# A change to a kernel

A Trainium2 kernel in Tile. Each change is traced through the code before it is run; then its result is given, and at the end why.

## The inputs

From the reference program:

~~~python
kernel_name = 'mk_conv_attn_hybrid_d2_conv_nhwc384_2615e8'
~~~

The reference program's inputs, by name, type and shape:

~~~text
x: float32 [4, 32, 32, 384]
L0_conv_w_q: float32 [384, 384]
L0_conv_b_q: float32 [384]
L0_conv_w_off0: float32 [3, 3, 64, 384]
L0_conv_b_off0: float32 [384]
L0_conv_ln_g: float32 [384]
L0_conv_ln_b: float32 [384]
L0_conv_w_offp: float32 [64, 2]
L0_conv_w_k: float32 [384, 384]
L0_conv_b_k: float32 [384]
L0_conv_w_v: float32 [384, 384]
L0_conv_b_v: float32 [384]
L0_conv_w_out: float32 [384, 384]
L0_conv_b_out: float32 [384]
L0_conv_rpe: float32 [63, 63, 6]
L1_attn_qkv_w: float32 [384, 1152]
L1_attn_qkv_b: float32 [1152]
L1_attn_proj_w: float32 [384, 384]
L1_attn_proj_b: float32 [384]
L1_attn_lambda_k1: float32 [12, 32]
L1_attn_lambda_v1: float32 [12, 32]
L1_attn_lambda_k2: float32 [12, 32]
L1_attn_lambda_v2: float32 [12, 32]
L1_ffn_gate_w: float32 [384, 4]
L1_ffn_gate_b: float32 [4]
L1_ffn_w1: float32 [4, 384, 1536]
L1_ffn_b1: float32 [4, 1536]
L1_ffn_w2: float32 [4, 1536, 384]
L1_ffn_b2: float32 [4, 384]
~~~

## The kernel

This version passes the check below. Parts that the changes do not touch are left out, as marked.

~~~python
import math
from contextlib import ExitStack
import numpy as np
import concourse.bass as bass
import concourse.tile as tile
from concourse import mybir
from concourse.masks import make_identity
from concourse._compat import with_exitstack
F32 = mybir.dt.float32
I32 = mybir.dt.int32
AF = mybir.ActivationFunctionType
ALU = mybir.AluOpType
# ... lines 13 to 16 left out
B, HI, WI, NC = 4, 32, 32, 384
N = HI * WI
NB = N // P
CK = NC // P
G, GC = 6, 64
# ... lines 22 to 30 left out
E_N, HID = 4, 1536
HC = HID // P
CAP = N * B + 512
# ... lines 34 to 40 left out
class Plan:
# ... lines 42 to 45 left out
    def step(self, name, engine, cost, rank, run, needs=(), takes=(), gives=(), lag=0.0, after=0.0):
        own = name[:-1] if isinstance(name, tuple) else name
        takes, gives = ([t if isinstance(t, tuple) else (t, own) for t in g] for g in (takes, gives))
        self.steps.append((name, engine, cost, rank, run, list(needs), takes, gives, lag, after))
    def chain(self, name, parts, costs, more):
        name = name if isinstance(name, tuple) else (name,)
        last = []
        for i, (engine, cost, rank) in enumerate(costs):
            kw = dict(more.get(i, {}))
            needs = kw.pop("needs", []) + last
            last = [name + (i,)]
            self.step(last[0], engine, cost, rank, lambda: next(parts), needs, **kw)
    def emit(self, begin):
        never = 1e9
        free = dict(begin)
        left = {e: sorted((s for s in self.steps if s[1] == e), key=lambda s: s[3]) for e in begin}
        done, held, back = {}, {b: [] for b in self.bufs}, {}
        order = []
        while any(left.values()):
            best, at = None, never
            for e, steps in left.items():
                for s in steps:
                    t = max([free[e], s[9]] + [done.get(n, never) for n in s[5]])
                    for b, _ in s[6]:
                        i = len(held[b]) - self.bufs[b]
                        if i >= 0:
                            t = max(t, back.get((b, held[b][i]), never))
                    if t < at - 1e-6:
                        best, at = s, t
            name, e, cost, _, run, _, takes, gives, lag, _ = best
            left[e].remove(best)
            free[e] = at + cost
            done[name] = free[e] + lag + self.LAG
            for b, key in takes:
                held[b].append(key)
            for got in gives:
                back[got] = done[name]
            order.append((at, len(order), run, name, e, free[e]))
        order.sort(key=lambda o: o[:2])
        for o in order:
            o[2]()
        return order
# ... lines 88 to 100 left out
):
# ... lines 102 to 112 left out
    BK, BV, BQ, BO = CK, 2 * CK, 3 * CK, 4 * CK
# ... lines 114 to 118 left out
    bw = [ab.tile([P, NB, G, 4], F32, tag=f"bw{b}", name=f"bw{b}") for b in range(B)]
# ... lines 120 to 127 left out
    widx = [ab.tile([P, NB, G], I32, tag=f"widx{b}", name=f"widx{b}") for b in range(B)]
    q_d = [dram.tile([CK, P, N], F32, tag=f"q_d{b}", name=f"q_d{b}") for b in range(B)]
    k_d = [dram.tile([CK, P, N], F32, tag=f"k_d{b}", name=f"k_d{b}") for b in range(B)]
    v_d = [dram.tile([N, NC], F32, tag=f"v_d{b}", name=f"v_d{b}") for b in range(B)]
    img = [dram.tile([G * NPIX, 2 * GC], F32, tag=f"img{b}", name=f"img{b}") for b in range(B)]
    x1_d = [dram.tile([N, NC], F32, tag=f"x1_d{b}", name=f"x1_d{b}") for b in range(B)]
    tables = [dram.tile([2 * F_N * U_N, WIN], F32, tag=f"table{g}", name=f"table{g}") for g in range(G // 2)]
    tn_d = dram.tile([B * N, NC], F32, tag="tn_d", name="tn_d")
# ... lines 136 to 152 left out
    early = early_ctx.enter_context(tc.tile_pool(name="early", bufs=1))
    xT0 = early.tile([P, CK, N], F32, tag="xT0", name="xT0")
    x0 = early.tile([P, NB, NC], F32, tag="x0", name="xr0")
    qkvw = early.tile([P, CK, 3 * NC], F32, tag="qkvw", name="qkvw")
    bkv = early.tile([P, 2 * NC], F32, tag="bkv", name="bkv")
    wk, wv = qkvw[:, :, 0:NC], qkvw[:, :, NC : 2 * NC]
    shifts = [
        [ab.tile([P, CK], F32, tag=f"{n}{b}", name=f"{n}{b}") for n in ("gs", "gt")] for b in range(B)
    ]
    xss = {}
    def turn(pt, b, f, c):
        for j in range(4):
            nc.tensor.transpose(
                pt[:, j * P : (j + 1) * P], xss[b, f][:, j, c * P : (c + 1) * P], ident
            )
    def turn_copy(pt, b, f, c):
        sc, sh_ = shifts[b]
        nc.scalar.activation(
            xT0[:, c, f * 512 : (f + 1) * 512], pt, AF.Identity,
            scale=sc[:, c : c + 1], bias=sh_[:, c : c + 1],
        )
# ... lines 174 to 184 left out
    def keys_store(kt, b, f, c):
        nc.sync.dma_start(k_d[b][c][:, f * 512 : (f + 1) * 512], kt)
    def values_of(ps, f, k4):
        for cc in range(CK):
            nc.tensor.matmul(
                ps[:, :NC],
                xT0[:, cc, f * 512 + k4 * P : f * 512 + (k4 + 1) * P],
                wv[:, cc, :],
                start=(cc == 0),
                stop=(cc == CK - 1),
            )
    def values_copy(ps, k4):
        nc.scalar.copy(qkvw[:, k4 % 3, 2 * NC : 3 * NC], ps[:, :NC])
    def values_store(b, f, k4):
        k = 4 * f + k4
        nc.sync.dma_start(v_d[b][k * P : (k + 1) * P, :], qkvw[:, k4 % 3, 2 * NC : 3 * NC])
    with tc.tile_pool(name="a_w", bufs=1) as aw, tc.tile_pool(name="a_1", bufs=1) as a1, tc.tile_pool(
        name="a_2", bufs=2
    ) as a2, tc.tile_pool(name="a_3", bufs=2) as a3, tc.tile_pool(name="a_s", bufs=2) as asm, tc.tile_pool(
# ... lines 204 to 206 left out
    ) as ptr, tc.tile_pool(name="a_st", bufs=1, space=PSUM) as pst:
        by_hand = ExitStack()
        by_hand.enter_context(
            tc.manual_schedule(
                engines={
                    mybir.EngineType.PE, mybir.EngineType.Activation, mybir.EngineType.DVE,
                    mybir.EngineType.SP, mybir.EngineType.Pool,
# ... lines 214 to 216 left out
        K4 = NB // 2
        plan = Plan(tr=3, mm=2, cv=2, st=1, xin=3, xT=2, oT=2, o=2, pr=1, ga=4, xs00=1, xs01=1, xs10=1, xs11=1, xsT0=1, xsT1=1, kt=5, mv=3, off=3, w=3, pidx=5, w4=5, vt0=1, vt1=1, vt2=1, sh=1)
        step = plan.step
# ... lines 220 to 228 left out
        blank = a1.tile([P, K4, NC], F32, tag="pr", name="blank")
# ... lines 230 to 233 left out
        nc.gpsimd.memset(blank[:, :, 1], float(2 * B * N))
# ... lines 235 to 242 left out
        for at, src, n in (
# ... lines 244 to 247 left out
        ):
            nc.scalar.dma_start(rows[at : at + n, :], src.rearrange("(a p) -> a p", p=P))
# ... lines 250 to 267 left out
        step("wq", "SP", 3.0, 1, load(wq, chunks(w_q)))
        w_taps = w_off0.rearrange("i j c d -> c (i j) d")
        for g in range(G):
            r0 = (g % 2) * GC
            step(
                ("wc", g), "SP", 1.5, 3,
                load(wc[r0 : r0 + GC, :, g // 2, :], w_taps[:, :, g * GC : (g + 1) * GC]),
            )
        step("wk", "SP", 2.8, 6, load(wk, chunks(w_k)))
        step("wv", "SP", 2.8, 6, load(wv, chunks(w_v)))
# ... lines 278 to 287 left out
        step("small", "Pool", 14.0, 0, small_loads)
        step("parts", "DVE", 1.0, 5, small_parts, ["small"])
# ... lines 290 to 335 left out
        plan.chain(
            "grp", group_columns(), [("PE", 0.6, -3), ("DVE", 0.3, -3)], {0: {"takes": ["tr"]}, 1: {"gives": ["tr"]}}
        )
        plan.chain(
            "u", half_pixels(), [("PE", 0.8, 4.5), ("DVE", 0.4, 4), ("DVE", 2.0, 9)],
            {0: {"takes": ["mm"], "after": 9.0}, 1: {"gives": ["mm"]}},
        )
        plan.chain(
            "cols", columns(), [("PE", 0.4, 4), ("DVE", 0.4, 4), ("Pool", 1.5, 9)],
            {0: {"takes": ["tr"], "after": 11.0}, 1: {"gives": ["tr"]}},
# ... lines 346 to 370 left out
        for g in range(G // 2):
            for i, j0 in enumerate(range(0, WIN, 5)):
                plan.chain(
                    ("sh", g, i), shifted(g, j0),
                    [("PE", 1.0, 200 + g), ("DVE" if g == 0 and i % 2 else "ACT", 1.05, 200 + g)],
                    {
                        0: {"takes": ["tr"] + ([("sh", g)] if i == 0 else []), "needs": [("u", 2)] + ([("sh", g, 0, 0)] if i else [])},
                        1: {"gives": ["tr"]},
                    },
                )
            for hh in range(2):
                step(
                    ("table", g, hh), "SP", 4.5, 25, (lambda g=g, hh=hh: store_table(g, hh)),
                    [("sh", g, i, 1) for i in range(7)], gives=[("sh", g)] if hh else [], lag=3.0,
                )
        xin = {}
        def load_image(b, f):
            xin[b, f] = t = a2.tile([P, K4, NC], F32, tag="xin", bufs=3, name=f"x{b}_{f}")
# ... lines 389 to 399 left out
        for b in range(B):
            for f in range(2):
                step(
                    ("x", b, f), "SP", 3.3, (0, 2, 10, 14)[b], (lambda b=b, f=f: load_image(b, f)),
                    takes=[("xin", (b, f))], lag=1.6,
                )
            for i in range(2 * G):
                step(
                    ("rec", b, i), "SP", 1.5, (4, 9, 13, 17)[b], (lambda b=b, i=i: load_records(b, i)),
                    lag=4.0,
# ... lines 410 to 441 left out
        def group_norm(b):
# ... lines 443 to 462 left out
            a = asm.tile([32, 1], F32, tag="ga_", name=f"ga{b}")
# ... lines 464 to 493 left out
            for e in range(2):
                at = 0 if e == 0 else HI
                nc.sync.dma_start(iv[:, at, :, e, :], bc(edge[:, :], 1, WP))
# ... lines 497 to 548 left out
        def convolved(b, f, c):
            at = places["cv"] = 1 - places.get("cv", 1)
            ps = [t[:, at, :] for t in pcv_s]
# ... lines 552 to 566 left out
            for s in range(2):
                at = BO + 2 * c + s
                oT = a2.tile([P, 256], F32, tag="oT", bufs=4, name=f"oT{b}_{f}_{c}_{s}")
                nc.scalar.activation(oT, ps[s], AF.Identity, bias=cols[:, at : at + 1])
                oTs.append(oT)
            yield
            if (b, f) not in os_:
                os_[b, f] = a2.tile([P, K4, NC], F32, tag="o", name=f"o{b}_{f}")
# ... lines 575 to 591 left out
        def offsets(b, k0, n):
            f, q0 = divmod(k0, K4)
            o = os_[b, f][:, q0 : q0 + n, :]
            blocks = slice(k0, k0 + n)
            def small(tag, *dims, dt=F32, bufs=3):
                t = asm.tile([P, K4, *dims], dt, tag=tag, bufs=bufs, name=f"{tag}{b}_{k0}")
                return t[:, :n]
            mv = small("omv", 2)
            for k in range(n):
                st = asm.tile([P, 6], F32, tag="bn", name=f"obn{b}_{k0 + k}")
# ... lines 602 to 625 left out
            for t_ in range(2):
                pr = a1.tile([P, K4, NC], F32, tag="pr", name=f"pr{b}_{t_}_{k0}")[:, :n]
# ... lines 628 to 634 left out
                nc.vector.tensor_reduce(
                    off[:, :, :, t_], pr.rearrange("p k (g c) -> p k g c", c=GC), AX.X, ALU.add
# ... lines 637 to 658 left out
            pidx = small("pidx", G, dt=I32, bufs=5)
            nc.vector.tensor_tensor(pidx, ad, bc(base[:, 0, :], 1, n), ALU.add)
            pidxs.update({(b, k0 + k): pidx[:, k] for k in range(n)})
# ... lines 662 to 673 left out
            w4s.update({(b, k0 + k): w4[:, k] for k in range(n)})
# ... lines 675 to 681 left out
            for t_, at in ((1, 0), (0, 2)):
                nc.vector.tensor_scalar(
                    bw[b][:, blocks, :, at], s[:, :, :, t_], -1.0, 1.0, ALU.mult, ALU.add
                )
                nc.vector.tensor_copy(bw[b][:, blocks, :, at + 1], s[:, :, :, t_])
# ... lines 687 to 694 left out
        xss.update({
            (b, f): (spare, x0)[b % 2][:, 4 * f : 4 * f + 4, :] for b in range(B) for f in range(2)
        })
        def fetch(b, k):
            ga = a3.tile([P, G, 2, 2 * GC], F32, tag="ga", bufs=4, name=f"ga{b}_{k}")
            for g in range(G):
                nc.gpsimd.indirect_dma_start(
                    out=ga[:, g].rearrange("p s c -> p (s c)"),
# ... lines 703 to 708 left out
            gas[b, k] = ga
        def sampled(b, k):
            f, k4 = divmod(k, 4)
            ga = gas.pop((b, k))
            v = ga.rearrange("p g s (e c) -> p (g s e) c", c=GC)
# ... lines 714 to 717 left out
            nc.vector.tensor_tensor(d, ga[:, :, 0, :], ga[:, :, 1, :], ALU.add)
            nc.vector.tensor_tensor(
                xss[b, f][:, k4, :].rearrange("p (g c) -> p g c", c=GC),
                d[:, :, :GC], d[:, :, GC:], ALU.add,
            )
        def turned(b, f, c):
            pt = ptr.tile([P, 512], F32, tag="tr", name=f"pt_xs{b}_{c}_{f}")
            turn(pt, b, f, c)
            yield
            turn_copy(pt, b, f, c)
            yield
        def keys(b, f, c):
# ... lines 730 to 735 left out
            keys_store(kt, b, f, c)
            yield
        def values_(b, f, k4):
            ps = pmm.tile([P, 512], F32, tag="mm", name=f"psv{b}_{f}_{k4}")
            values_of(ps, f, k4)
            yield
            values_copy(ps, k4)
            yield
            values_store(b, f, k4)
            yield
        every = range(CK)
        for b in range(B):
            q_at, c_at, x_at = QUERIES[b], CONV[b], KEYS[b]
            before = QUERIES[b - 1] if b else 0
            for f in range(2):
                for c in every:
                    plan.chain(
                        ("T", b, f, c), channels(b, f, c),
                        [("PE", 0.65, before + 6.0 + f), ("ACT", 0.65, 3), ("DVE", 0.72, 3)],
                        {
                            0: {
                                "takes": ["tr"] + ([("xT", (b, f))] if c == 0 else []),
                                "gives": [("xin", (b, f))] if c == CK - 1 else [], "needs": [("x", b, f)] + ([("T", b, f, 0, 0)] if c else []),
                            },
                            1: {"gives": ["tr"]},
                        },
                    )
            plan.chain(
                ("S", b), group_norm(b),
                [
                    ("DVE", 0.35, 2), ("PE", 0.5, -2), ("DVE", 0.2, 1), ("PE", 0.8, -2), ("DVE", 0.65, 1),
                    ("PE", 0.5, -2), ("DVE", 0.15, 1), ("ACT", 1.0, 1), ("DVE", 0.85, 1), ("PE", 1.2, -2),
                    ("DVE", 0.35, 1), ("ACT", 1.8, 1), ("ACT", 2.2, 1), ("PE", 0.75, 0), ("DVE", 0.6, 4 if b else 2),
                    ("SP", 1.0, 4 if b else 1), ("SP", 8.0, 4 if b else 1),
                ],
                {
                    0: {"needs": [("T", b, f, c, 2) for f in range(2) for c in every] + [("grp", 1)]},
                    15: {"lag": 2.5}, 16: {"lag": 3.0},
                    **{i: {"takes": [("st", (b, i))]} for i in (1, 3, 5, 9, 13)},
                    **{i + 1: {"gives": [("st", (b, i))]} for i in (1, 3, 5, 9, 13)},
                },
            )
            for c in every if b == 0 else ():
                plan.chain(
                    ("H", c), next_row(c), [("PE", 0.5, -9), ("ACT", 0.3, 1)],
                    {
                        0: {"takes": ["mm"], "needs": [("S", 0, 12), "wq"]},
                        1: {"gives": ["mm"], "needs": [("cols", 1)]},
                    },
                )
            for f in range(2):
                for c in every:
                    plan.chain(
                        ("Q", b, f, c), queries(b, f, c),
                        [("PE", 2.8, q_at + f if b or f else -10), ("ACT", 1.4, 2), ("SP", 1.2, 5)],
                        {
                            0: {
                                "takes": ["mm"], "gives": [("xT", (b, f))] if c == CK - 1 else [],
                                "needs": [("S", b, 11 + f), "wq"] + ([("H", 2, 0)] if b == 0 and f else []),
                            },
                            1: {
                                "takes": ["kt"], "gives": ["mm"],
                                "needs": [("cols", 1)]
                                + ([("C", b - 1, g, c, 0) for g in range(2)] if b else []),
                            },
                            2: {"gives": ["kt"], "lag": 2.5},
                        },
                    )
            for f in range(2):
                for c in every:
                    plan.chain(
                        ("C", b, f, c), convolved(b, f, c),
                        [
                            ("PE", 4.3, c_at + 10 * f + c if b or f else c - 8), ("ACT", 0.95, 2),
                            ("PE", 0.7, c_at - 5 if b or f else -8), ("ACT", 0.75, 2),
                        ],
                        {
                            0: {
                                "takes": ["cv"],
                                "needs": [("Q", b, g, c, 1) for g in range(2 if b or f else 1)]
                                + ([("H", c, 1)] if b == 0 else []) + [("wc", g) for g in range(G)],
                            },
                            1: {"takes": ["oT"], "gives": ["cv"]},
                            2: {"takes": ["tr"] + ([("o", (b, f))] if c == 0 else []), "gives": ["oT"],
                                "needs": [("C", b, f, 0, 2)] if c else [],
                            },
                            3: {"gives": ["tr"]},
                        },
                    )
# ... lines 825 to 839 stand in the diff
                                "needs": [("C", b, f, c, 3) for c in every] + ["parts"],
                                "takes": [("mv", (b, k0))],
                            },
                            2: {"gives": [("mv", (b, k0))]},
                            7: {"takes": [("pr", (b, k0, 0)), ("off", (b, k0))]},
                            8: {"gives": [("pr", (b, k0, 0))]},
                            9: {
                                "takes": [("pr", (b, k0, 1))], "gives": [("o", (b, f))] if o_done else [],
                                "needs": [("N", b, k0 - n, 9)] if i else [],
                            },
                            10: {"gives": [("pr", (b, k0, 1))]},
                            12: {"gives": [("off", (b, k0))], "takes": [("w", (b, k0)), ("pidx", (b, k0))]},
                            13: {"gives": [("w", (b, k0))], "takes": [("w4", (b, k0))]},
                        },
                    )
                for k in range(4 * f, 4 * f + 4):
                    k0 = k // sizes[0] * sizes[0]
# ... lines 857 to 868 stand in the diff
                if b == B - 1:
                    continue
                for c in every:
                    plan.chain(
                        ("X", b, f, c), turned(b, f, c),
                        [("PE", 0.65, x_at + 10 * f - 1), ("ACT", 0.85, 2)],
                        {
# ... lines 876 to 886 stand in the diff
                        [("PE", 2.8, x_at + 10 * f + (0.5, 1.5, 3.5)[c]), ("ACT", 0.75, 2), ("SP", 1.2, 5)],
                        {
                            0: {"takes": ["mm"], "needs": [("X", b, f, i, 1) for i in every] + ["wk"]},
                            1: {"takes": ["kt"], "gives": ["mm"]}, 2: {"gives": ["kt"], "lag": 2.5},
                        },
                    )
                for k4 in range(4):
                    plan.chain(
                        ("V", b, f, k4), values_(b, f, k4),
                        [("PE", 2.1, x_at + 10 * f + (4.5, 5.5, 7, 8)[k4]), ("ACT", 0.55, 2), ("SP", 0.9, 5)],
                        {
                            0: {
                                "takes": ["mm"], "gives": [(f"xsT{f}", (b, f))] if k4 == 3 else [],
                                "needs": [("X", b, f, i, 1) for i in every] + ["wv"],
                            },
                            1: {"takes": [(f"vt{k4 % 3}", (b, f, k4))], "gives": ["mm"]},
# ... lines 903 to 909 stand in the diff
        for k in range(NB):
            st = small.tile([P, 6], F32, tag="bn", name=f"{name}bn{b}_{k}")
            nc.vector.bn_stats(st, x[:, k, :])
            nc.vector.bn_aggr(mv[:, k, :], st)
        r = rstd_of(small, mv[:, :, 1], 1e-5, [P, NB], f"{name}r{b}")
        for k in range(NB):
            t = pool.tile([P, NC], F32, tag=tag, name=f"{name}{b}_{k}")
            nc.vector.tensor_scalar(
                t, x[:, k, :], mv[:, k, 0:1], r[:, k : k + 1], ALU.subtract, ALU.mult
            )
            yield k, t
    def load_early():
        nc.sync.dma_start(x0, x1_d[0].rearrange("(k p) c -> p k c", p=P))
        nc.sync.dma_start(qkvw, qkv_w.rearrange("(a p) d -> p a d", p=P))
        nc.sync.dma_start(bkv, bc(qkv_b[NC : 3 * NC], 0, P))
    with tc.tile_pool(name="b_w", bufs=1) as bwp, tc.tile_pool(name="b_qkv", bufs=2) as bq, tc.tile_pool(
        name="b_win", bufs=4
    ) as bwin, tc.tile_pool(name="b_t", bufs=4) as bt, tc.tile_pool(name="b_o", bufs=2) as bo_, tc.tile_pool(
        name="b_s", bufs=6
    ) as bS, tc.tile_pool(name="b_m", bufs=2) as bm, tc.tile_pool(name="b_ao", bufs=1) as bao, tc.tile_pool(
        name="b_y", bufs=3
    ) as by, tc.tile_pool(name="b_ps", bufs=1, space=PSUM) as bps:
        wo = bwp.tile([P, CK, NC], F32, tag="wo", name="wo")
        nc.sync.dma_start(wo, w_out.rearrange("(a p) d -> p a d", p=P))
        bo = bwp.tile([P, NC], F32, tag="bo", name="bo")
        nc.sync.dma_start(bo, bc(b_out, 0, P))
        units = [(b, h) for b in range(B) for h in range(G)]
        ao = {}
        heads = {}
        HALF = [slice(e * GC, (e + 1) * GC) for e in range(2)]
        FULL = [slice(f * 512, (f + 1) * 512) for f in range(2)]
        SYNC = mybir.DependencyInfo(mybir.DependencyClass.Sync, mybir.DependencyReason.DATA)
        KP = NB // 2
        NP = KP * len(units)
        def load_qk(u):
            b, h = u
            c, r0 = h // 2, (h % 2) * GC
            q = bq.tile([P, N], F32, tag="q", name=f"q{b}_{h}")
            k = bq.tile([P, NB, GC], F32, tag="k", name=f"k{b}_{h}")
            ks = k_d[b][c][r0 : r0 + GC, :].rearrange("p (a e j) -> p a e j", e=2, j=GC)
            for e in range(2):
                nc.sync.dma_start(q[HALF[e], :], q_d[b][c][r0 : r0 + GC, :])
                nc.sync.dma_start(k[HALF[e]], ks[:, :, 1 - e, :])
            return q, k
        def load_v(i):
            b, h = units[i]
            v = bq.tile([P, NB, GC], F32, tag="v", name=f"v{b}_{h}")
            nc.sync.dma_start(
                v, v_d[b][:, h * GC : (h + 1) * GC].rearrange("(k p) c -> p k c", p=P)
            )
            vs[i] = v
        wins, ts, os_, pss, Ss, turns = {}, {}, {}, {}, {}, {}
        qk, vs, ms, nms, pbss, pos, avs = {}, {}, {}, {}, {}, {}, {}
        def fetch_windows(p):
            if p < NP:
                b, h = units[p // KP]
                for e in range(2):
                    nb = 2 * (p % KP) + e
# ... lines 968 to 986 left out
        def lower(p, e):
            if p < NP:
                tf = ts[p, e].rearrange("p y x -> p (y x)")
                nc.vector.scalar_tensor_tensor(
                    tf, wins.pop((p, e))[:, WIN:], weight(p, e, 1), tf, ALU.mult, ALU.add
# ... lines 992 to 997 left out
        def scores(p, step):
# ... lines 999 to 1001 left out
            if step == 0:
                if kp == 0:
                    qk[i] = load_qk(units[i])
                pss[p] = bps.tile([P, 2, N], F32, tag="s", name=f"ps{p}")
            q, k = qk[i]
            ps = pss[p]
            e, d = 1 - step, step
            made = []
            for f in range(2):
                for r in range(2):
                    made.append(nc.tensor.matmul(
                        ps[HALF[1 - r], e, FULL[f]], k[HALF[r], 2 * kp + e, :], q[HALF[r], FULL[f]],
                        start=(step == 0), stop=(step == 1),
                    ))
                for r in range(2):
                    made.append(nc.tensor.matmul(
                        ps[HALF[r], d, FULL[f]], ident[HALF[r], HALF[r]], os_[p, d][HALF[r], FULL[f]],
                        start=(step == 0), stop=(step == 1),
                    ))
            if step == 0:
# ... lines 1022 to 1032 left out
        def right(p):
            if p < NP:
                ps = pss.pop(p)
                st = bS.tile([P, 2, N], F32, tag="S", name=f"S{p}")
                for e in range(2):
                    nc.vector.scalar_tensor_tensor(
                        st[:, e, :].rearrange("p (y x) -> p y x", x=WI),
                        ts.pop((p, e))[:, :, 1:WIN],
# ... lines 1041 to 1047 left out
        def running(p):
            if p < NP:
                i, kp = divmod(p, KP)
                if kp == 1:
                    ms[i] = bm.tile([P, 2, N], F32, tag="m", bufs=1, name=f"m{i}")
# ... lines 1053 to 1056 left out
        def highest(i, part):
            if i >= len(units):
                return
            if part == 0:
                pm = bps.tile([P, NB, P], F32, tag="x", name=f"pm{i}")
                m = ms.pop(i)
# ... lines 1063 to 1065 left out
            else:
                nm = bm.tile([P, NB], F32, tag="nm", name=f"nm{i}")
                nc.vector.tensor_reduce(nm, nms[i], AX.X, ALU.max, negate=True)
                nms[i] = nm
        def spread(i, part):
            if not 0 <= i < len(units):
                return
            if part == 0:
                col = nms.pop(i)
                pb = bps.tile([P, N], F32, tag="x", name=f"pb{i}")
# ... lines 1076 to 1083 left out
            else:
                pbs = bm.tile([P, N], F32, tag="pbs", bufs=1, name=f"pbs{i}")
# ... lines 1086 to 1093 left out
        def values(p, part):
# ... lines 1095 to 1097 left out
            if kp == 0 and part == 0:
                pos[i] = [bps.tile([P, 512], F32, tag=f"o{g}", name=f"po{i}_{g}") for g in range(2)]
            first, last = kp == 0, kp == KP - 1
            for e in range(2):
                for f in range(2):
                    if part == 0:
# ... lines 1104 to 1119 left out
            if part == 1:
# ... lines 1121 to 1131 left out
        state = {}
        def to_queries(i, part):
# ... lines 1134 to 1137 left out
            if part == 0:
                pr = bps.tile([P, 2, 512], F32, tag="x", name=f"pr{i}")
                av = avs.pop(i)
# ... lines 1141 to 1145 left out
                    nc.tensor.matmul(
                        pr[:, 1, 2 * j : 2 * j + 2], av[:, 1, j * P : (j + 1) * P], pick,
                        start=True, stop=True,
                    )
                state["pr"] = pr
            else:
                pr = state.pop("pr")
                ri = bm.tile([P, NB], F32, tag="ri", name=f"ri{i}")
                nc.vector.reciprocal(ri, pr[:, 1, :NB])
                if h % 2 == 0:
                    heads[b] = bao.tile([P, NB, P], F32, tag="at", name=f"at{b}_{h}")
                nc.vector.tensor_tensor(
                    heads[b].rearrange("p (f j) c -> p j f c", f=2)[:, :, :, r0 : r0 + GC],
                    pr[:, 0].rearrange("p (j f c) -> p j f c", f=2, c=GC),
                    bc(ri.rearrange("p (j f) -> p j f", f=2), 3, GC),
                    ALU.mult,
                )
        waiting = []
        def to_channels(i, part):
            if not 0 <= i < len(units) or units[i][1] % 2 == 0:
                return
            b, h = units[i]
            if part == 0:
                pi = bps.tile([P, N], F32, tag="x", name=f"pi{i}")
                for j in range(NB):
                    nc.tensor.transpose(pi[:, j * P : (j + 1) * P], heads[b][:, j, :], ident)
                state["pi"] = pi
            else:
                if h == 1:
                    ao[b] = bao.tile([P, CK, N], F32, tag="ao", bufs=2, name=f"ao{b}")
                at_ = BV + h // 2
                nc.scalar.activation(
                    ao[b][:, h // 2, :], state.pop("pi"), AF.Identity, bias=cols[:, at_ : at_ + 1]
                )
                if h == G - 1:
                    waiting.extend((b, k) for k in range(NB))
        def project(part, py=None):
            if part == 0:
                if not waiting:
                    return
                b, k = waiting.pop(0)
                xk = by.tile([P, NC], F32, tag="xk", bufs=3, name=f"xk{b}_{k}")
                nc.sync.dma_start(xk, xs_in[b, k * P : (k + 1) * P, :])
                if py is None:
                    py = bps.tile([P, 512], F32, tag="x", name=f"y{b}_{k}")
                for c in range(CK):
                    nc.tensor.matmul(
                        py[:, :NC],
                        ao[b][:, c, k * P : (k + 1) * P],
                        wo[:, c, :],
                        start=(c == 0),
                        stop=(c == CK - 1),
                    )
                state["y"] = b, k, xk, py
            elif part == 1 and "y" in state:
                nc.gpsimd.tensor_tensor(state["y"][2], state["y"][2], bo, ALU.add)
            elif part == 2 and "y" in state:
                b, k, xk, py = state.pop("y")
# ... lines 1204 to 1235 stand in the diff
                mybir.EngineType.Pool,
            }
        ):
            load_v(0)
            load_v(1)
            for p in range(2):
                fetch_windows(p)
            for p in range(2):
                for e in range(2):
                    upper(p, e)
                    lower(p, e)
                    if p == 0:
                        left(p, e)
                fetch_windows(p + 2)
            scores(0, 0)
            turn_over(0)
            scores(0, 1)
            for e in range(2):
                left(1, e)
            right(0)
            for g in range(NP + 7):
                i, kp = divmod(g, KP)
                values(g - 5, 0)
                scores(g + 1, 0)
                for e in range(2):
                    upper(g + 2, e)
                if kp == 0:
                    spread(i - 1, 1)
                    for e in range(2):
                        lower(g + 2, e)
                else:
                    running(g)
                    if kp == 2:
# ... lines 1269 to 1275 stand in the diff
                    to_channels(i - 2, 0)
                    to_channels(i - 2, 1)
                minus(g - 4)
                weights_of(g - 4)
                scores(g + 1, 1)
                if kp == 0:
                    out_of(g - 5)
                elif kp == KP - 1:
                    highest(i, 0)
                    highest(i, 1)
                    spread(i, 0)
# ... lines 1287 to 1293 stand in the diff
                        lower(g + 2, e)
                    left(g + 2, e)
                fetch_windows(g + 4)
                if kp % 2 == 0:
                    project(1)
                right(g + 1)
                if g == 15 * KP:
                    load_early()
                if g == NP + 3:
                    for k, t in layer_norm(by, bm, x0, 0, "c_ln", tag="xk"):
                        if k % 4 == 0:
                            pt = bps.tile([P, 4, 512], F32, tag="s", name=f"c_tr0_{k}")
                        for c in range(CK):
                            nc.tensor.transpose(
                                pt[:, k % 4, c * P : (c + 1) * P], t[:, c * P : (c + 1) * P], ident
                            )
                        nc.scalar.copy(
                            xT0[:, :, k * P : (k + 1) * P],
                            pt[:, k % 4, :NC].rearrange("p (c j) -> p c j", c=CK),
                        )
            project(2)
            spots = [("x", 2), ("o0", 1), ("o1", 1)]
            while waiting:
                tag, n = spots.pop(0)
                spots.append((tag, n))
                py = bps.tile([P, n, 512], F32, tag=tag, name=f"y_{tag}_{len(waiting)}")
                for i in range(n):
                    project(0, py[:, i, :])
                    project(1)
                    project(2)
    ab_ctx.close()
    xpool = early_ctx.enter_context(tc.tile_pool(name="x", bufs=1))
    xb = [x0]
    for b in range(1, B):
        t = xpool.tile([P, NB, NC], F32, tag=f"x{b}", name=f"xr{b}")
        xb.append(t)
    cw = early_ctx.enter_context(tc.tile_pool(name="c_w", bufs=1))
    projw = cw.tile([P, CK, NC], F32, tag="projw", name="projw")
    nc.sync.dma_start(projw, proj_w.rearrange("(a p) d -> p a d", p=P))
    bproj = cw.tile([P, NC], F32, tag="bproj", name="bproj")
    nc.sync.dma_start(bproj, bc(proj_b, 0, P))
    gm = cw.tile([P, CK, P], F32, tag="gm", name="gm")
    nc.sync.dma_start(gm, bc(c_gauss, 1, CK))
    lam = []
    for n, (lk, lv) in enumerate(((lam_k1, lam_v1), (lam_k2, lam_v2))):
        lt = []
        for src in (lk, lv):
            t = cw.tile([P, CK, D1], F32, tag=f"lam{len(lt)}", name=f"lam{n}_{len(lt)}")
            for c in range(CK):
                nc.sync.dma_start(t[:, c, :], bc(src[4 * c : 4 * c + 4, :], 1, D1))
            lt.append(t)
        nc.vector.tensor_tensor(lt[0], lt[0], lt[1], ALU.mult)
        s = cw.tile([P, CK], F32, tag=f"lams{n}", name=f"lams{n}")
        nc.vector.tensor_reduce(s, lt[0], AX.X, ALU.add)
        nc.scalar.activation(s, s, AF.Exp)
        lam.append(s)
    lf = cw.tile([P, CK], F32, tag="lf", name="lf")
    nc.vector.tensor_tensor(lf, lam[0], lam[1], ALU.subtract)
    lam_init = 0.8 - 0.6 * math.exp(-0.3 * (2 - 1))
# ... lines 1353 to 1355 left out
    for b in range(1, B):
# ... lines 1357 to 1359 left out
    rt = ctx.enter_context(tc.tile_pool(name="rt", bufs=1, side="right"))
# ... lines 1361 to 1373 left out
    ent = [rt.tile([P, NB, 2, 4], F32, tag=f"ent{b}", name=f"ent{b}") for b in range(B)]
    tok = rt.tile([P, NB], I32, tag="tok", name="tok")
    nc.gpsimd.iota(tok, pattern=[[P, NB]], base=0, channel_multiplier=1)
    for b in range(B):
        for s_ in range(2):
            for j in range(2):
                nc.vector.tensor_scalar(ent[b][:, :, s_, j], tok, float(b * N), None, ALU.add)
            nc.vector.memset(ent[b][:, :, s_, 3], 0.0)
    run = rt.tile([P, E_N], F32, tag="run", name="run")
    at = rt.tile([P, E_N], F32, tag="at", name="at")
    for e in range(E_N):
        nc.gpsimd.memset(run[:, e : e + 1], float(e * CAP))
        nc.gpsimd.memset(at[:, e : e + 1], float(e * CAP))
# ... lines 1387 to 1395 left out
    SP = [mybir.EngineType.SP]
    def fetch(j, pool, small):
# ... lines 1398 to 1400 left out
        e = nc.values_load(
            btab[0:1, i, 0:1], engines=SP, min_val=0, max_val=E_N - 1,
            skip_runtime_bounds_check_because=why,
        )
        r = nc.values_load(
            btab[0:1, i, 1:2], engines=SP, min_val=0, max_val=ROWS - size,
# ... lines 1407 to 1415 left out
        for k in range(size // P):
            nc.gpsimd.indirect_dma_start(
                out=xr[:, k, :],
                out_offset=None,
                in_=tn_d[: (b + 1) * N, :],
# ... lines 1421 to 1435 left out
    def turn(d, i, pool):
        d["xT"] = xT = pool.tile([P, CK, 512], F32, tag="dxT", name=f"d_xT{i}")
        for c in range(CK):
            pt = ltr.tile([P, 512], F32, tag="tr", name=f"e_tr{i}_{c}")
            for k in range(d["size"] // P):
                nc.tensor.transpose(
                    pt[:, k * P : (k + 1) * P], d["xr"][:, k, c * P : (c + 1) * P], ident
                )
            nc.vector.tensor_copy(xT[:, c, : d["size"]], pt[:, : d["size"]])
    ltr = ctx.enter_context(tc.tile_pool(name="l_tr", bufs=2, space=PSUM))
    lmm = ctx.enter_context(tc.tile_pool(name="l_mm", bufs=4, space=PSUM))
# ... lines 1447 to 1449 left out
    ) as cs:
# ... lines 1451 to 1460 left out
        def gate(b):
# ... lines 1462 to 1468 left out
            pl = lmm.tile([P, 512], F32, tag="mm", name=f"pl{b}")
            for f in range(2):
# ... lines 1471 to 1481 left out
                for c in range(CK):
                    for t in range(2):
                        r0 = 32 * (2 * f + t)
                        nc.tensor.matmul(
                            pl[r0 : r0 + 32, :256], gw[:, c, :], tT[:, c, t * 256 : (t + 1) * 256],
                            start=(c == 0), stop=(c == CK - 1),
                        )
                r0 = b * N + f * (N // 2)
                nc.sync.dma_start(tn_d[r0 : r0 + N // 2, :].rearrange("(k p) c -> p k c", p=P), tn)
                yield
            ls = cs.tile([P, 256], F32, tag="ls", bufs=1, name=f"ls{b}")
            nc.scalar.copy(ls, pl[:, :256])
# ... lines 1494 to 1505 left out
            nc.vector.tensor_reduce(mx, sc, AX.X, ALU.max)
            nc.vector.tensor_tensor(sc, sc, bc(mx[:, :], 2, E_N), ALU.subtract)
            nc.scalar.activation(sc, sc, AF.Exp)
            nc.vector.tensor_reduce(mx, sc, AX.X, ALU.add)
# ... lines 1510 to 1519 left out
            nc.vector.tensor_reduce(cnt, gt, AX.X, ALU.add)
# ... lines 1521 to 1523 left out
            nc.vector.tensor_reduce(mx, sc, AX.X, ALU.add)
# ... lines 1525 to 1548 left out
            for s_ in range(2):
# ... lines 1550 to 1552 left out
                nc.vector.tensor_reduce(sl, t, AX.X, ALU.add)
# ... lines 1554 to 1558 left out
                nc.vector.tensor_reduce(ent[b][:, :, s_, 2], t, AX.X, ALU.add)
# ... lines 1560 to 1571 left out
            for ph, size, n in PHASES:
                if ph == b:
# ... lines 1574 to 1576 left out
                    nc.vector.tensor_tensor(a, run[0:1, :], at[0:1, :], ALU.subtract)
# ... lines 1578 to 1594 left out
                    nc.vector.scalar_tensor_tensor(
                        v, pa, float(-size), at[0:1, :], ALU.mult, ALU.add
# ... lines 1597 to 1612 left out
                    if not last:
# ... lines 1614 to 1616 left out
                        nc.vector.scalar_tensor_tensor(
                            at[0:1, :], pa, float(size), at[0:1, :], ALU.mult, ALU.add
                        )
                i0 += n
        state = {}
        def keys(b):
            xT = c1.tile([P, CK, N], F32, tag="xT", name=f"c_xT{b}") if b % 2 else xT0
# ... lines 1624 to 1640 left out
            late = []
            for k in range(NB):
                kv = c2.tile([P, 2 * NC], F32, tag="kv", name=f"kv{b}_{k}")
                for n in range(2):
# ... lines 1645 to 1653 left out
                    nc.vector.tensor_tensor(
                        kv[:, n * NC : (n + 1) * NC], ps[:, :NC], bkv[:, n * NC : (n + 1) * NC], ALU.add
# ... lines 1656 to 1661 left out
                late.append((k, fm))
                if k:
                    product(*late.pop(0))
                yield
            product(*late.pop(0))
            am = c2.tile([P, CK, P], F32, tag="am", name=f"am{b}")
            nc.vector.tensor_tensor(am, pa, gm, ALU.mult)
            state[b] = xT, am
            yield
        def outputs(b):
            xT, am = state.pop(b)
# ... lines 1673 to 1721 left out
        for b in range(B):
            ahead = keys(b + 1) if b + 1 < B else iter(())
            behind = outputs(b)
            left = True
            while left:
                left = False
                for part in (ahead, behind, behind):
                    left = next(part, part) is not part or left
# ... lines 1730 to 1736 left out
    ) as dh:
# ... lines 1738 to 1770 left out
        def second_layer(d, u):
# ... lines 1772 to 1774 left out
            h = d.pop(("h", u))
# ... lines 1776 to 1783 left out
        def rows_so_far(d):
            i, nk = d["j"], d["size"] // P
            d["rows"] = rows = d2p.tile([P, 4, NC], F32, tag="rows", name=f"rows{i}")
            for s_ in range(nk):
                nc.gpsimd.indirect_dma_start(
                    out=rows[:, s_, :],
                    out_offset=None,
                    in_=out_r[: (d["b"] + 1) * N, :],
# ... lines 1792 to 1796 left out
        def to_rows(d):
            i, nk = d["j"], d["size"] // P
            rows, acc = d["rows"], d["acc"]
            for s_ in range(nk):
# ... lines 1801 to 1803 left out
                i_ = nc.gpsimd.indirect_dma_start(
# ... lines 1805 to 1808 left out
                    bounds_check=B * N - 1,
# ... lines 1810 to 1818 left out
        turn(first, 0, d2p)
        for t in range(-2, len(units)):
            if t >= 0:
# ... lines 1822 to 1824 left out
                if u == n - 3 and j + 1 < N_BLK:
                    turn(ds[j + 1], j + 1, d2p)
# ... lines 1827 to 1830 left out
            if t < 0:
                continue
# ... lines 1833 to 1846 left out
def _constants():
    tok = np.arange(N).reshape(NB, P).T
# ... lines 1849 to 1864 left out
def kernel(**inputs):
# ... lines 1866 to 1876 left out
    args.append(nc.dram_tensor("out_0", (B, HI, WI, NC), F32, kind="ExternalOutput").ap())
# ... lines 1878 to 1881 left out
~~~

## The check

Each version is built for the chip and then run in the instruction-level simulator with its race detector on. The run must end, and the outputs must be finite and agree with the reference within bounds. A version can fail by a data race, a semaphore race, a deadlock, NaN or inf, wrong values, a read of memory that it has not written, or a refusal by the build. The simulator fills memory that was never written with NaN and refuses most reads of bytes that still belong to an earlier tile. Tile gives a tile its slot at its first write; tiles of one tag take their slots in the order in which the code first writes them, while other ready work may be reordered; a deadlock over slots is found when the kernel is built.

## Change 1, to the kernel above

~~~diff
--- before.py
+++ after.py
@@ -825,15 +825,15 @@
                 sizes = (K4 // 2, K4 // 2) if b == f == 0 else (K4,)
                 for i, n in enumerate(sizes):
                     k0, r = K4 * f + i * n, n / K4
-                    o_done = i == len(sizes) - 1
+                    o_done, at = i == len(sizes) - 1, 3 + b + 2 * i - (2 if b == f == 0 else 0)
                     plan.chain(
                         ("N", b, k0), offsets(b, k0, n),
                         [
-                            ("DVE", 2.8 * r + 0.2, 3 + b + 0.2 * i), ("ACT", 1.6, 1), ("DVE", 1.2, 3 + b + 0.2 * i), ("ACT", 2.9 * r, 1),
-                            ("DVE", 1.7 * r + 0.1, 3 + b + 0.2 * i), ("DVE", 1.7 * r + 0.1, 3 + b + 0.2 * i), ("ACT", 1.4 * r + 1.4, 1),
-                            ("DVE", 1.7 * r + 0.1, 3 + b + 0.2 * i), ("DVE", 1.7 * r + 0.1, 3 + b + 0.2 * i),
-                            ("DVE", 1.7 * r + 0.1, 3 + b + 0.2 * i), ("DVE", 1.7 * r + 0.1, 3 + b + 0.2 * i), ("ACT", 1.6, 1),
-                            ("DVE", 2.2, 2), ("DVE", 1.5, 2.5 + b), ("DVE", 2.8, 7 + b),
+                            ("DVE", 2.8 * r + 0.2, at), ("ACT", 1.6, 1 + i), ("DVE", 1.2, at), ("ACT", 2.9 * r, 1 + i),
+                            ("DVE", 1.7 * r + 0.1, at), ("DVE", 1.7 * r + 0.1, at), ("ACT", 1.4 * r + 1.4, 1 + i),
+                            ("DVE", 1.7 * r + 0.1, at), ("DVE", 1.7 * r + 0.1, at),
+                            ("DVE", 1.7 * r + 0.1, at), ("DVE", 1.7 * r + 0.1, at), ("ACT", 1.6, 1 + i),
+                            ("DVE", 2.2, 2 + i), ("DVE", 1.5, 2.5 + b), ("DVE", 2.8, 7 + b),
                         ],
                         {
                             0: {
@@ -857,12 +857,15 @@
                     done = (k + 1) % sizes[0] == 0
                     step(
                         ("G", b, k), "Pool", 8.6, 1 + b + 0.01 * k, (lambda b=b, k=k: fetch(b, k)),
-                        [("N", b, k0, 12), ("S", b, 16)] + [("rec", b, i) for i in range(2 * G)],
-                        takes=[("ga", (b, k))], gives=[("pidx", (b, k0))] if done else [], lag=2.6,
-                    )
+                        [("N", b, k0, 12), ("S", b, 16)] + [("rec", b, i) for i in range(2 * G)]
+                        + [("G", b - 1, i) for i in range(NB) if b]
+                        + [("G", b, i) for i in range(k0) if b == B - 2],
+                        takes=[("ga", (b, k))], gives=[("pidx", (b, k0))] if done else [],
+                    )
+                    step(("L", b, k), "queue", 0.0, 0, lambda: None, [("G", b, k)], lag=2.6)
                     step(
                         ("M", b, k), "DVE", 3.4, 2.2 + b, (lambda b=b, k=k: sampled(b, k)),
-                        [("G", b, k), ("N", b, k0, 13)] + ([("M", b, k - 1)] if k % K4 else []),
+                        [("L", b, k), ("N", b, k0, 13)] + ([("M", b, k - 1)] if k % K4 else []),
                         takes=[(f"xs{b % 2}{f}", (b, f))] if k % K4 == 0 else [],
                         gives=[("ga", (b, k))] + ([("w4", (b, k0))] if done else []),
                     )
@@ -876,11 +879,14 @@
                             0: {
                                 "takes": ["tr"] + ([(f"xsT{f}", (b, f))] if c == 0 else []),
                                 "gives": [(f"xs{b % 2}{f}", (b, f))] if c == CK - 1 else [],
-                                "needs": [("M", b, k) for k in range(4 * f, 4 * f + 4)] + ([("X", b, f, 0, 0)] if c else []),
+                                "needs": [("M", b, k) for k in range(4 * f, 4 * f + 4)] + ([("X", b, f, 0, 0)] if c else [])
+                                + ([("X", b, 0, 2, 0)] if b == B - 2 and f else []),
                             },
                             1: {"gives": ["tr"]},
                         },
                     )
+                if (b, f) == (B - 2, 1):
+                    continue
                 for c in every:
                     plan.chain(
                         ("K", b, f, c), keys(b, f, c),
@@ -903,7 +909,7 @@
                             2: {"gives": [(f"vt{k4 % 3}", (b, f, k4))], "lag": 2.5},
                         },
                     )
-        plan.emit({"ACT": 4.5, "Pool": 9.0, "DVE": 1.0, "PE": 2.0, "SP": 0.5})
+        plan.emit({"ACT": 4.5, "Pool": 9.0, "DVE": 1.0, "PE": 2.0, "SP": 0.5, "queue": 0.0})
         by_hand.close()
     def layer_norm(pool, small, x, b, name, tag="ln"):
         mv = small.tile([P, NB, 2], F32, tag="mv", name=f"{name}mv{b}")
@@ -1204,32 +1210,33 @@
                 nc.vector.tensor_tensor(xk, py[:, :NC], xk, ALU.add)
                 nc.sync.dma_start(x1_d[b][k * P : (k + 1) * P, :], xk)
         late = []
-        for f in range(2):
-            late += [("t", f, (0, 1)), ("t", f, (2,))]
-            late += [("k", f, c) for c in range(CK)] + [("v", f, k4) for k4 in range(4)]
-        def last_image(part):
+        for b, f in ((B - 2, 1), (B - 1, 0), (B - 1, 1)):
+            if b == B - 1:
+                late += [("t", b, f, (0, 1)), ("t", b, f, (2,))]
+            late += [("k", b, f, c) for c in range(CK)] + [("v", b, f, k4) for k4 in range(4)]
+        def last_pieces(part):
             if part == 0 and late and not waiting:
-                what, f, at = late.pop(0)
+                what, b, f, at = late.pop(0)
                 pl = bps.tile([P, 2, 512], F32, tag="x", name=f"pl{len(late)}")
                 if what == "t":
                     for i, c in enumerate(at):
-                        turn(pl[:, i, :], B - 1, f, c)
+                        turn(pl[:, i, :], b, f, c)
                 elif what == "k":
                     keys_of(pl[:, 0, :], f, at)
                 else:
                     values_of(pl[:, 0, :], f, at)
-                state["late"] = what, f, at, pl
+                state["late"] = what, b, f, at, pl
             elif part == 1 and "late" in state:
-                what, f, at, pl = state.pop("late")
+                what, b, f, at, pl = state.pop("late")
                 if what == "t":
                     for i, c in enumerate(at):
-                        turn_copy(pl[:, i, :], B - 1, f, c)
+                        turn_copy(pl[:, i, :], b, f, c)
                 elif what == "k":
                     keys_copy(bkv[:, 0:512], pl[:, 0, :], at)
-                    keys_store(bkv[:, 0:512], B - 1, f, at)
+                    keys_store(bkv[:, 0:512], b, f, at)
                 else:
                     values_copy(pl[:, 0, :], at)
-                    values_store(B - 1, f, at)
+                    values_store(b, f, at)
         with tc.manual_schedule(
             engines={
                 mybir.EngineType.PE, mybir.EngineType.Activation, mybir.EngineType.DVE,
@@ -1269,7 +1276,7 @@
                         to_queries(i - 2, 1)
                     else:
                         project(2)
-                        last_image(1)
+                        last_pieces(1)
                 turn_over(g + 1)
                 values(g - 5, 1)
                 if kp == 2:
@@ -1287,7 +1294,7 @@
                 elif kp == 1:
                     to_queries(i - 2, 0)
                 if kp % 2 == 0:
-                    last_image(0)
+                    last_pieces(0)
                     project(0)
                 for e in range(2):
                     if kp:
~~~

### Trace

1. The diff, hunk by hunk.
 - N chain: DVE ranks become `at = 3 + b + 2 * i - (2 if b == f == 0 else 0)`, ACT ranks `1 + i`. Issue order only.
 - G step: loses `lag=2.6`, gains needs on all `("G", b - 1, i)` and, for b = 2, on `("G", b, i)` below k0. A new step L on a pseudo engine "queue" carries the lag, and M needs L.
 - X chain: for b = 2, f = 1 the first part also needs `("X", 2, 0, 2, 0)`. Then `continue` drops K and V of (2, 1) from the plan.
 - `emit` gets "queue": 0.0.
 - `late` is rebuilt over (2, 1), (3, 0), (3, 1), and `last_image` becomes `last_pieces`, carrying b. It touches xT0, qkvw, bkv, PSUM tag "x", k_d and v_d.
 - Two call sites are renamed.

2. Does the pseudo engine break `emit`? `left` is built for every key of `begin`, so L steps are scheduled. Cost 0.0 leaves `free["queue"]` at the step's time, and `run` is `lambda: None`, so nothing is issued. `done[L]` is G's end plus both lags, later than G. Closed by `left = {e: ... for e in begin}`.

3. Can the new G needs make a cycle, leaving `best` None? G(1, 0) needs G(0, 0..7). Those need ga slots, which M(0, k) gives back; M(0, k) needs L(0, k), N part 13 and an xs slot. Nothing there needs G(1, ·). For b = 2, G(2, 4) needs G(2, 0..3), earlier in rank as well. M(3, k) takes xs10 and xs11, given back by X(1, f, 2, 0), which is still planned. No back edge appears among the printed needs.

4. Is anything left waiting after K and V of (2, 1) go? V(2, 1, 3) gave xsT1. The only next taker would be X(3, 1), but `if b == B - 1: continue` means it is never planned. The mm, kt and vt entries are both taken and given inside the dropped chains. Nothing starves.
 pidx is now given back 2.6 earlier in the plan's clock. G is still emitted before a step that starts at `done[G]`, and the real slot wait is Tile's. The N ranks only choose among ready steps, and each chain keeps its `last` need.

5. Data for the moved pieces of (2, 1). X(2, 1) still writes xT0[:, :, 512:1024] in the plan. `late` begins with k and v of (2, 1), ahead of t(3, 0) and t(3, 1), so t(3, 1) overwrites columns 512 on only after their readers. The new name b reaches `turn`, `turn_copy`, `keys_store` and `values_store` in their parameter order. The bodies of keys_of and keys_copy are left out; their calls keep their arguments.

6. Count of `late`. Before: 2 × (2 + 3 + 4) = 18 entries. After: 7 + 9 + 9 = 25. Numbering from 1: 1–7 are (2, 1); 8–16 are (3, 0); 17–18 are t(3, 1); 19–21 are k(3, 1, 0..2); 22–25 are v(3, 1, 0..3).

7. How fast are they popped? `last_pieces(0)` is reached at `if kp % 2 == 0`, so at kp 0 and 2, with KP = 4: two chances per unit i. Part 1 runs in the `else` of `if kp == 2`, so at kp 1 and 3. Both calls of the old name are in the diff, so no other call site remains. A pop also needs `not waiting`.

8. When does `waiting` hold rows? `to_channels(i - 2, ·)` at kp 2 extends it by NB = 8 when unit i − 2 has h = 5: at i = 7, 13 and 19. That comes before `last_pieces(0)` in the same trip. `project(0)` pops one at each even kp, so 8 pops last from i = 7 kp 2 to i = 11 kp 0.

9. Run by hand:
 - i = 0..6: 14 pieces; i = 7 kp 0: piece 15.
 - i = 7 kp 2 to i = 11 kp 0: blocked.
 - i = 11 kp 2: 16 (v(3, 0, 3)); i = 12: 17 and 18, both t(3, 1); i = 13 kp 0: 19, k(3, 1, 0).
 - i = 13 kp 2 to i = 17 kp 0: blocked.
 - i = 17 kp 2: 20; i = 18: 21 and 22; i = 19 kp 0: 23, v(3, 1, 1).
 - i = 19 kp 2 to i = 23 kp 0: blocked.
 - i = 23 kp 2 (g = 94): 24; i = 24 kp 0 (g = 96): 25.
 The old list's 18 entries ended at i = 12 kp 2, which explains why that one was in time.

10. Who needs these pieces, and when? Pieces 1–7 are done by i = 3, well before image 2's first unit, 12. The keys of image 3: `load_qk(units[18])` runs in `scores(72, 0)` at g = 71 and reads k_d[3][0], stored after piece 19. c = 1 is loaded at g = 79 and c = 2 at g = 87, after pieces 20 and 21 have been stored. So keys are written before they are read.

11. The values of image 3: `load_v(i)` reads `v_d[b][:, ...]` for all 1024 tokens. The later call sites of load_v are left out, but unit 18 is used by `values(g - 5, ...)` with p = 72, so at g = 77, and its `v` must have been loaded by then. Pieces 24 and 25, token blocks k = 6 and 7, are stored only at g = 95 and 97. Even block 5 is popped at g = 76 and stored at g = 77. Tile orders accesses as the code writes them, so the load precedes those stores and the later store merely waits for it. Rows 768–1023 of v_d[3] have no earlier writer: `v_d{b}` is a separate DRAM tile per image, and values_store is its printed writer. The load therefore reads the NaN fill.

12. Second consequence: `if g == 15 * KP: load_early()` at g = 60 (i = 15) overwrites x0, qkvw and bkv with the next stage's data. Pieces 20–25 run later, so they multiply by the wrong wk and wv, and values_copy and keys_copy then damage the new qkvw and bkv. Under the old list nothing ran after i = 12. These keys are finite but wrong. Tile orders the accesses, so no race follows.

13. Could a hidden extra `project(0)` drain `waiting` faster? The printed three parts pass a single `state["y"]` between them once per even kp, so two drains per unit is what the lines show.

14. Ranking. Wrong keys from piece 20 on (step 12) would by themselves give finite errors in image 3. The unwritten v rows (step 11) are certain on every schedule, because the program order itself is wrong. They put NaN into the value matmuls of unit 18, near g = 77, and the simulator shows such memory as NaN. The forecast is a failure by NaN, whose root is a read of DRAM rows not yet stored; a report naming the unwritten read itself is the nearest alternative, and wrong values come after it.

Verdict before the run: it produces NaN or inf (chance of passing: 5 in 100).

### Result

The version produced NaN or inf.

~~~text
NonfiniteError: v_d3_98 has 32768 nan elements, 50%
~~~

## Trying a fix

Step 11's fault: 32768 at 50% fits one head's 1024 by 64 read of `v_d[3]`, 512 rows unwritten, likely blocks 4 to 7, from pieces 22 to 25. Repair: 19 pieces, two value blocks each, using both banks of `pl`; this also ends step 12.

~~~diff
--- before.py
+++ after.py
@@ -1214,5 +1214,5 @@
             if b == B - 1:
                 late += [("t", b, f, (0, 1)), ("t", b, f, (2,))]
-            late += [("k", b, f, c) for c in range(CK)] + [("v", b, f, k4) for k4 in range(4)]
+            late += [("k", b, f, c) for c in range(CK)] + [("v", b, f, k4s) for k4s in ((0, 1), (2, 3))]
         def last_pieces(part):
             if part == 0 and late and not waiting:
@@ -1225,5 +1225,6 @@
                     keys_of(pl[:, 0, :], f, at)
                 else:
-                    values_of(pl[:, 0, :], f, at)
+                    for i, k4 in enumerate(at):
+                        values_of(pl[:, i, :], f, k4)
                 state["late"] = what, b, f, at, pl
             elif part == 1 and "late" in state:
@@ -1236,6 +1237,7 @@
                     keys_store(bkv[:, 0:512], b, f, at)
                 else:
-                    values_copy(pl[:, 0, :], at)
-                    values_store(b, f, at)
+                    for i, k4 in enumerate(at):
+                        values_copy(pl[:, i, :], k4)
+                        values_store(b, f, k4)
         with tc.manual_schedule(
             engines={
~~~

The list shrinks to 5 + 7 + 7 = 19 pieces. By step 9's slots the last is popped at i = 13 kp 0 and stored at g = 53, before `load_early` at g = 60 and before unit 18. Each pair writes separate banks and two different `k4 % 3` buffers. No slot is spare before the next block of rows, and a fault of the reordered plan could have been hidden, which leaves moderate doubt. Chance of passing: 85 in 100.

The patched version passed the check.

The pass agrees with the forecast; the patched version was not run on a chip. The patch cures the fault: fewer entries put the last stores ahead of their reads, and every moved piece of the change stays. It gives up separate value pieces, and one slot then serves two blocks. The two edited places that unpack the pair were not tested apart. That the unwritten rows are blocks 4 to 7 rests on the left-out call of `load_v`.

## Why change 1 failed

Where one of two accesses to the same bytes is a write, Tile keeps them in the order in which the code writes them, so a load written before a store cannot see that store; the check then shows the unwritten rows as NaN. Before the change the 18 entries were used up by i = 12, kp 2, ahead of every such load and of `load_early()`. A chip would be harmed too (not run): it would load whatever bytes DRAM held.

The trace in hindsight. The forecast was right, and steps 9 and 11 decided it with the pop schedule and the load's deadline. Step 11's bound, "Rows 768–1023", is true but narrow: by the step's own count block 5 is stored only within g = 77, after `values(g - 5, 0)`. The message's 50% fits 512 unwritten rows, likely 512–1023, which would put the load before the store at g = 75 in program order. With the call site of `load_v` left out, rows 640–1023 was the best bound available. Step 14 expected NaN in the value matmuls; the message already names `v_d3_98`. Step 12's second fault, entries 20–25 running after `load_early()` at g = 60, is real by the code but reported by no run; the patched version lacks it, since its 19th entry is stored at g = 53. Step 13's doubt about faster draining gets no support from the runs. Two summaries are incomplete, and nothing turns on either. Step 1 gives `at` as the DVE ranks of N, but part 12 gets `2 + i`, and parts 13 and 14 keep their ranks. Step 8 leaves out i = 25, kp 2 (g = 102), when unit 23 fills `waiting` again, after the last pop at g = 96.

To carry over. When a change lengthens a work list that a fixed schedule pops and another queue can block, count the trip of each last store against the first load of its data and against any reload of the buffers the work uses.
